# A change to a kernel

A Trainium2 kernel in raw Bass. Each change is traced through the code before it is run; then its result is given, and at the end why.

## The inputs

From the reference program:

~~~python
kernel_name = 'mk_seq_preln_d1_jaxref_r8_8a84ef'
~~~

The reference program's inputs, by name, type and shape:

~~~text
L0_attn_x: float32 [8, 512, 128]
L0_attn_W_qkv: float32 [384, 128]
L0_attn_b_qkv: float32 [384]
L0_attn_W_proj: float32 [128, 128]
L0_attn_b_proj: float32 [128]
L0_ffn_Wg: float32 [128, 8]
L0_ffn_alpha: float32 [8]
L0_ffn_ln_w: float32 [8, 128]
L0_ffn_ln_b: float32 [8, 128]
L0_ffn_fc1_w: float32 [8, 128, 512]
L0_ffn_fc1_b: float32 [8, 512]
L0_ffn_fc2_w: float32 [8, 512, 128]
L0_ffn_fc2_b: float32 [8, 128]
~~~

## The kernel

This version passes the check below. Parts that the changes do not touch are left out, as marked.

~~~python
import math
from contextlib import ExitStack
import numpy as np
import concourse.bass as bass
from concourse import mybir
F32, BF16, U32, I32 = mybir.dt.float32, mybir.dt.bfloat16, mybir.dt.uint32, mybir.dt.int32
ALU = mybir.AluOpType
ACT = mybir.ActivationFunctionType
AX = mybir.AxisListType
P = 128
EPS = 1e-5
NEG = -3.0e38
PARTS = 3
PART_STEP = (0, 2, 3)
STACKED = ((0, 0, 0, 1, 1, 2), (0, 1, 2, 0, 1, 0))
PRODUCTS = len(STACKED[0])
MAX_ROW = P - PARTS
K1, K2 = MAX_ROW, MAX_ROW + PARTS
HPG = 4
BANKFUL = ((4, 1), (3, 1), (2, 2), (1, 4))
UNIT = tuple((blocks, tuple(range(h, h + n))) for blocks, n in BANKFUL for h in range(0, HPG, n))
UNITS = len(UNIT)
ROW_END = tuple(max(u for u in range(UNITS) if UNIT[u][0] == blocks) for blocks in (4, 3, 2, 1))
PV_ORDER = tuple(sorted(range(len(ROW_END)), key=lambda row: ROW_END[row]))
LAG = 24
PV_LAG = 7
FRONT = {"ln_stats": 1, "ln_agg": 3, "xnT": 8, "q": 10, "k": 13, "v": 30}
APPLY = (6, 6, 6, 6)
SPLIT = ((11, 12, 13, 15), (14, 15, 16, 18))
SECOND_HALF = 23
GROUP = {"max_parts": 11, "maxT": 17}
BACK = {"residual": 25, "o_load": 42, "o_invert": 50, "o_spread": 57, "o_scale": 61,
        "proj": 64}
ROUTE = (("acc_store", 99), ("r_stats1", 100), ("r_agg1", 103), ("r_xf", 107), ("r_stats2", 108), ("xfT", 109),
         ("r_agg2", 112), ("gate", 114), ("r_z", 116), ("r_top", 118), ("r_exp", 119), ("r_copy", 119),
         ("r_comb", 122), ("rank", 124))
DISPATCH = 127
SLOTS = 6
P_RING = 12
CAP = 4096
REGION = CAP + 512
TILE = 512
ROW = 132
ID, GATE = 128, 129
EARLY, EARLY_BATCHES = 5, 6
TILES = 23
Z_RING, W_RING = 4, 3
AUX = 8
def build(nc, x, wqT, wkT, wvT, bq, bk, bv, wpT, bp, wg, alpha, wpack, out):
    B, T, C = x.shape
    E = wg.shape[1]
    F = 4 * C
    D = 8
    H = C // D
    NT = T // P
    NG = H // HPG
    G = B * NG
    NK = F // P
    SCALE = float(D) ** -0.5
    extra = {}
    def at(n, *stage):
        extra.setdefault(n, []).append(stage)
# ... lines 63 to 67 left out
            at(n + APPLY[tile], "ln_apply", b, tile)
# ... lines 69 to 103 left out
    MISC = ("xnT", "q", "k", "v", "maxT", "proj", "xfT", "gate", "rank")
    schedule, unread = [], []
    def read_misc():
        while unread:
            schedule.append(("read", unread.pop()))
    def add(*stages):
        for s in stages:
            if s[0] in MISC:
                read_misc()
                unread.append(s)
            schedule.append(s)
# ... lines 115 to 121 left out
    END = G * UNITS + LAG
# ... lines 123 to 129 left out
        if 0 <= pg < G and pu in ROW_END:
            add(("pv", pg, ROW_END.index(pu)))
        add(*extra.pop(n, []))
    rest = sorted(extra.items())
    late = [s for n, stages in rest for s in stages]
    LATE = {6: {"r_top": 0, "r_exp": 0, "r_copy": 0, "r_comb": 1, "rank": 2, "dispatch": 3},
            7: {"o_load": 2, "o_invert": 4, "o_spread": 5, "o_scale": 7, "proj": 8, "acc_store": 9, "r_stats1": 9,
                "r_agg1": 9, "r_xf": 9, "r_stats2": 9, "xfT": 10, "r_agg2": 9, "gate": 11, "r_z": 11, "r_top": 12,
                "r_exp": 12, "r_copy": 12, "r_comb": 12, "rank": 13, "dispatch": 14}}
    LATE_TABLE = 14
    placed = {}
    for s in late:
        place = LATE_TABLE if s[0] in ("table", "pad_rows") else LATE[s[1]][s[0]]
        placed.setdefault(place, []).append(s)
    add(("load", 0), ("load", 1), ("turn_z", 0))
    for i in range(TILES + 1):
        for place in range(3):
            read_misc()
            if place == 0 and i < TILES:
                add(("fc1", i))
                if i + 2 < TILES and i + 2 != EARLY and i + 2 != EARLY + 1:
                    add(("load", i + 2))
            if place == 1:
                if i + 1 < TILES and i + 1 != EARLY:
                    add(("turn_z", i + 1))
# ... lines 155 to 158 left out
            add(*placed.pop(3 * i + place, []))
        if i == EARLY - 1:
            read_misc()
            add(("load", EARLY), ("load", EARLY + 1), ("turn_z", EARLY))
    read_misc()
    assert not placed
    misc_no = {}
    for s in schedule:
        if s[0] in MISC:
            misc_no[s] = len(misc_no)
# ... lines 169 to 174 left out
    with ExitStack() as ctx:
        def sb(name, shape, dt=F32, life=ctx):
            return life.enter_context(nc.sbuf_tensor(name, shape, dt))
        def sem(name):
            return ctx.enter_context(nc.semaphore(name))
        slots = ctx.enter_context(nc.psum_tensor("slots", [P, SLOTS, 512], F32))
        acc_bank = ctx.enter_context(nc.psum_tensor("acc_bank", [P, 512], F32))
        misc = ctx.enter_context(nc.psum_tensor("misc", [P, 512], F32))
        ident = sb("ident", [P, P])
# ... lines 184 to 188 left out
        expert_ids = sb("expert_ids", [P, 2 * NT, E])
        tri_b = sb("tri_b", [P, P], BF16)
        ones_b = sb("ones_b", [P, P], BF16)
        token_ids = sb("token_ids", [P, B * NT], I32)
        steps_i = sb("steps_i", [P, E], I32)
        multiples = sb("multiples", [P, E])
        tiles_i = sb("tiles_i", [P, TILES], I32)
        tiles_f = sb("tiles_f", [P, TILES])
        upto = sb("upto", [P, E, E])
        region = sb("region", [P, E])
        blank = sb("blank", [P, TILE // P, ROW])
# ... lines 200 to 206 left out
        xt = sb("xt", [P, B * NT, C])
# ... lines 208 to 213 left out
        xfT = sb("xfT", [P, T])
# ... lines 215 to 226 left out
        base = sb("base", [P, E])
# ... lines 228 to 230 left out
        pos = sb("pos", [P, 2, 2 * NT], U32)
        ends = sb("ends", [P, E], I32)
        counts = sb("counts", [P, E])
        over = sb("over", [P, E, E])
        whole = sb("whole", [P, E])
        through = sb("through", [P, E])
        ahead = sb("ahead", [P, E])
# ... lines 238 to 244 left out
        o_dram = nc.dram_tensor("o_dram", [B, NG, P, T], F32, kind="Internal").ap()
        inv_dram = nc.dram_tensor("inv_dram", [B, H, T], F32, kind="Internal").ap()
        z_dram = nc.dram_tensor("z_dram", [E * REGION + TILE, ROW], F32, kind="Internal").ap()
        acc_dram = nc.dram_tensor("acc_dram", [B * T + TILE, C], F32, kind="Internal").ap()
        with ExitStack() as attention:
            def sb_a(name, shape, dt=F32):
                return sb(name, shape, dt, attention)
# ... lines 252 to 266 left out
            o_inv = sb_a("o_inv", [P, T])
        z_in = sb("z_in", [P, Z_RING, TILE // P, ROW])
        w_in = sb("w_in", [P, W_RING, F + NK * C + AUX])
        hdnT = sb("hdnT", [P, 2, TILE])
        hidden = sb("hidden", [P, 2, NK, TILE])
        yT = sb("yT", [P, 2, TILE])
        y = sb("y", [P, 2, TILE // P, C])
        s_x = [sem(f"s_x{b}") for b in range(B)]
        s_wqkv, s_wp, s_small = (sem(n) for n in ("s_wqkv", "s_wp", "s_small"))
        s_pool = sem("s_pool")
# ... lines 277 to 287 left out
        s_free = sem("s_free")
# ... lines 289 to 303 left out
        s_sel, s_pos, s_copy, s_table = sem("s_sel"), sem("s_pos"), sem("s_copy"), sem("s_table")
        s_blank, s_rows, s_ends = sem("s_blank"), sem("s_rows"), sem("s_ends")
        s_disp = [sem(f"s_disp{j}") for j in range(2)]
        s_acc = [sem(f"s_acc{j}") for j in range(2)]
        s_zin = [sem(f"s_zin{j}") for j in range(Z_RING)]
        s_win = [sem(f"s_win{j}") for j in range(W_RING)]
        s_tz, s_hdn, s_h, s_gelu = sem("s_tz"), sem("s_hdn"), sem("s_h"), sem("s_gelu")
        s_y, s_yT, s_ty, s_ys = sem("s_y"), sem("s_yT"), sem("s_ty"), sem("s_ys")
        s_add = sem("s_add")
        s_out = sem("s_out")
        def wait(eng, semaphore, value):
            if value > 0:
                eng.wait_ge(semaphore, value)
        def unit_of(n):
            g, u = divmod(n, UNITS)
            blocks, heads = UNIT[u]
            return g, u, blocks * P, heads
        def columns(n, slot):
            _, _, w, heads = unit_of(n)
            return slots[:, slot, 0:len(heads) * w].rearrange("p (h w) -> p h w", w=w)
        def probs_of(n):
            _, _, w, heads = unit_of(n)
            return probs[:, n % P_RING, 0:len(heads) * w].rearrange("p (h w) -> p h w", w=w)
        def wait_slot(eng, stage):
            i = slot_no[stage]
            if i >= SLOTS:
                kind, n = fills[i - SLOTS]
                wait(eng, s_max if kind == "pass1" else s_exp, n + 1)
            return i % SLOTS
        def wait_filled(eng, stage):
            wait(eng, s_fill, misc_no[stage] + 1)
        def list_of(i):
            return int(i >= EARLY)
        def weights(i):
            return w_in[:, i % W_RING, :]
        def aux(i, column):
            first = F + NK * C + column
            return w_in[:, i % W_RING, first:first + 1]
        block = ctx.enter_context(nc.Block())
        def walk(handlers, fills_misc=False):
            for s in schedule:
                if s[0] == "read" and not fills_misc:
                    s = s[1]
                elif s[0] in MISC and not fills_misc:
                    continue
                if s[0] in handlers:
                    handlers[s[0]](*s[1:])
        @block.sync
        def _(sp):
            def load_x(b):
                sp.dma_start(xt[:, NT * b:NT * b + NT, :],
                             x[b].rearrange("(n p) c -> p n c", p=P)).then_inc(s_x[b], 16)
# ... lines 356 to 384 left out
            def store_max(g):
                b, hg = divmod(g, NG)
                wait(sp, s_free, misc_no[("maxT", g)] + 1)
                sp.dma_start(stack[0][b % 2][MAX_ROW:K2, HPG * hg:HPG * hg + HPG, :], max_rows[:, g % 2, :])\
                  .then_inc(s_mrow[g % 2], 16)
            def store_o(g):
                b, hg = divmod(g, NG)
                wait(sp, s_pvout, g + 1)
                sp.dma_start(o_dram[b, hg], oT[:, g % 2, :]).then_inc(s_ostore[g % 2], 16)
# ... lines 394 to 402 left out
            def store_inverse(b):
                wait(sp, s_inv, b + 1)
                sp.dma_start(inv_dram[b].rearrange("h (a t) -> (h a) t", t=H * T // P), sums[:, :])\
                  .then_inc(s_invst, 16)
            def spread_inverse(b):
                sp.wait_ge(s_invst, 16 * (b + 1))
                wait(sp, s_on, b)
                sp.dma_start(o_inv[:, :], inv_dram[b].rearrange("h (a t) -> h a t", a=1).broadcast_to([H, D, T]))\
                  .then_inc(s_invload, 16)
            def init_rows():
                sp.wait_ge(s_blank, 1)
                sp.dma_start(z_dram[E * REGION:E * REGION + TILE, :].rearrange("(p n) w -> p n w", p=P), blank[:, :, :])\
                  .then_inc(s_rows, 16)
                sp.dma_start(acc_dram[B * T:B * T + TILE, :].rearrange("(p n) c -> p n c", p=P),
                             blank[:, :, 0:C]).then_inc(s_acc[0], 16)
            def pad_rows():
                sp.wait_ge(s_ends, 1)
                for e in range(E):
                    end = sp.value_load(ends[0:1, e:e + 1], min_val=REGION * e, max_val=REGION * e + CAP)
                    sp.dma_start(z_dram[bass.ds(end, TILE), :].rearrange("(p n) w -> p n w", p=P), blank[:, :, :])\
                      .then_inc(s_rows, 16)
            def store_acc(b):
                wait(sp, s_free, misc_no[("proj", b)] + 1)
                sp.dma_start(acc_dram[T * b:T * b + T, :].rearrange("(n p) c -> p n c", p=P),
                             xt[:, NT * b:NT * b + NT, :]).then_inc(s_acc[int(b >= EARLY_BATCHES)], 16)
            def load_tile(i):
                late = list_of(i)
                sp.wait_ge(s_table, late + 1)
                for j in range(2):
                    sp.wait_ge(s_disp[j], 16 * 2 * NT * (B if late else EARLY_BATCHES) // 2)
                if late:
                    sp.wait_ge(s_rows, 16 * (E + 1))
                row = sp.value_load(table[0:1, 0, i:i + 1], min_val=0, max_val=E * REGION)
                expert = sp.value_load(table[0:1, 1, i:i + 1], min_val=0, max_val=E - 1)
                wait(sp, s_add, 64 * (i + 1 - Z_RING))
                sp.dma_start(z_in[:, i % Z_RING, :, :],
                             z_dram[bass.ds(row, TILE), :].rearrange("(p n) w -> p n w", p=P))\
                  .then_inc(s_zin[i % Z_RING], 16)
                wait(sp, s_y, i + 1 - W_RING)
                wait(sp, s_yT, i + 1 - W_RING)
                sp.dma_start(weights(i), wpack[bass.ds(expert, 1), :, :].rearrange("a p w -> (a p) w"))\
                  .then_inc(s_win[i % W_RING], 16)
            walk({"stack": stack_up, "init_ones": init_ones, "load_x": load_x, "maxT": store_max, "o_store": store_o,
                  "o_load": load_o, "o_invert": store_inverse, "o_spread": spread_inverse, "init_rows": init_rows, "pad_rows": pad_rows,
                  "acc_store": store_acc, "load": load_tile})
            sp.wait_ge(s_add, 64 * TILES)
            sp.dma_start(out.rearrange("b (p n) c -> (b p) (n c)", p=16),
                         acc_dram[0:B * T, :].rearrange("(p n) c -> p (n c)", p=16 * B)).then_inc(s_out, 16)
            sp.wait_ge(s_out, 16)
        @block.tensor
        def _(pe):
            def claim(stage):
                wait(pe, s_free, misc_no[stage])
            def transpose_tiles(stage, src):
                for n in range(NT):
                    mm = pe.transpose(misc[:, n * P:n * P + P], src[:, n, :], ident[:, :])
                mm.then_inc(s_fill, 1)
# ... lines 460 to 465 left out
            def project(b, i, name):
                claim((name, b))
                pe.wait_ge(s_wqkv, 16 * 6)
                pe.matmul(misc[:, :], wqkv_s[:, i, :], xnT[:, :], start=True, stop=True).then_inc(s_fill, 1)
# ... lines 470 to 534 left out
            def turn_xf(b):
                claim(("xfT", b))
                wait(pe, s_xf, b + 1)
                transpose_tiles(("xfT", b), xf)
# ... lines 539 to 557 left out
            def turn_z(i):
                if i == 0:
                    wait(pe, s_exp, G * UNITS)
                pe.wait_ge(s_zin[i % Z_RING], 16 * (i // Z_RING + 1))
                wait(pe, s_hdn, i)
                for n in range(TILE // P):
                    mm = pe.transpose(slots[:, NK, n * P:n * P + P], z_in[:, i % Z_RING, n, 0:C], ident[:, :])
                mm.then_inc(s_tz, 1)
            def fc1(i):
                pe.wait_ge(s_win[i % W_RING], 16 * (i // W_RING + 1))
                wait(pe, s_hdn, i + 1)
                for k in range(NK):
                    wait(pe, s_gelu, NK * (i - 1) + k + 1)
                    pe.matmul(slots[:, k, :], weights(i)[:, k * P:k * P + P], hdnT[:, i % 2, :], start=True, stop=True)\
                      .then_inc(s_h, 1)
            def fc2(i):
                if i == 0:
                    wait(pe, s_pvout, G)
                wait(pe, s_yT, i)
                for k in range(NK):
                    wait(pe, s_gelu, NK * i + k + 1)
                    mm = pe.matmul(acc_bank[:, :], weights(i)[:, F + k * C:F + k * C + C], hidden[:, i % 2, k, :],
                                   start=k == 0, stop=k == NK - 1)
                mm.then_inc(s_y, 1)
            def turn_y(i):
                wait(pe, s_yT, i + 1)
                wait(pe, s_ys, i)
                for n in range(TILE // P):
                    mm = pe.transpose(slots[:, NK + 1, n * P:n * P + P], yT[:, i % 2, n * P:n * P + P], ident[:, :])
                mm.then_inc(s_ty, 1)
            walk({"xnT": turn_xn, "q": lambda b: project(b, 0, "q"), "k": lambda b: project(b, 1, "k"),
                  "v": project_v, "pass1": pass1, "pass2": pass2, "pv": pv, "maxT": turn_max,
# ... lines 590 to 592 left out
        def _(act):
            def copy_misc(stage, dst):
                wait_filled(act, stage)
                act.activation(dst, misc[:, :], ACT.Copy).then_inc(s_free, 1)
            def turn_xn(b):
                copy_misc(("xnT", b), xnT[:, :])
            def biased(b, i, name):
                wait_filled(act, (name, b))
                if b > 0:
                    wait(act, s_split, split_no[("split", b - 1, i, 3)] + 1)
                act.activation(qk32[:, i, :], misc[:, :], ACT.Identity, bias=bqk_s[:, i:i + 1]).then_inc(s_free, 1)
            def split(b, i, step):
                if step == 0 and b > 0:
                    for half in range(2):
                        act.wait_ge(s_stack[i][(b - 1) % 2][half], 16 * PRODUCTS * ((b - 1) // 2 + 1))
                if step == 0:
                    wait(act, s_free, misc_no[(("q", b), ("k", b))[i]] + 1)
                if step % 2 == 0:
                    wait(act, s_split, split_no[("split", b, i, step)])
                    act.activation(parts[:, i, step // 2, :], qk32[:, i, :], ACT.Copy).then_inc(s_split, 1)
            def pass2(n):
                slot = slot_no[("pass2", n)] % SLOTS
                wait(act, s_pass2, n + 1)
                if n >= P_RING:
                    old_g, old_u = divmod(n - P_RING, UNITS)
                    row = NT - UNIT[old_u][0]
                    wait(act, s_pv, NT * old_g + PV_ORDER.index(row) + 1)
                act.activation(probs_of(n), columns(n, slot), ACT.Exp, scale=SCALE).then_inc(s_exp, 1)
            def pv_out(g):
                wait(act, s_pv, NT * (g + 1))
                wait(act, s_ostore[g % 2], 16 * (g // 2))
                act.activation(oT[:, g % 2, :], acc_bank[:, :], ACT.Copy).then_inc(s_pvout, 1)
            def copy_z(b):
                wait(act, s_z, b + 1)
                act.activation(z[:, b % 2, 1, :, 0:C], z[:, b % 2, 0, :, 0:C], ACT.Copy).then_inc(s_copy, 1)
            def turn_z(i):
                wait(act, s_tz, i + 1)
                act.wait_ge(s_win[i % W_RING], 16 * (i // W_RING + 1))
                wait(act, s_h, NK * (i - 1))
                act.activation(hdnT[:, i % 2, :], slots[:, NK, :], ACT.Identity, scale=aux(i, 0), bias=aux(i, 1))\
                   .then_inc(s_hdn, 1)
            def fc1(i):
                wait(act, s_y, i - 1)
                for k in range(NK):
                    wait(act, s_h, NK * i + k + 1)
                    act.activation(hidden[:, i % 2, k, :], slots[:, k, :], ACT.Gelu_apprx_tanh, bias=aux(i, 2 + k))\
                       .then_inc(s_gelu, 1)
            walk({"xnT": turn_xn, "q": lambda b: biased(b, 0, "q"), "k": lambda b: biased(b, 1, "k"),
                  "split": split, "pass2": pass2, "pv_out": pv_out,
                  "xfT": lambda b: copy_misc(("xfT", b), xfT[:, :]),
                  "r_copy": copy_z, "turn_z": turn_z, "fc1": fc1})
        @block.vector
        def _(dve):
            chain = [0]
            def link(ins):
                ins.then_inc(s_ln, 1)
                chain[0] += 1
                dve.wait_ge(s_ln, chain[0])
# ... lines 651 to 670 left out
            def ln_stats(b):
                dve.wait_ge(s_x[b], 16)
                variance(xt[:, NT * b:NT * b + NT, :])
# ... lines 674 to 709 left out
            def invert(b):
                wait(dve, s_sums, 16 * (b + 1))
                dve.reciprocal(sums[:, :], sums[:, :]).then_inc(s_inv, 1)
            def scale_o(b):
                wait(dve, s_oload, 16 * (b + 1))
                wait(dve, s_invload, 16 * (b + 1))
                dve.tensor_tensor(onT[:, :], onT[:, :], o_inv[:, :], ALU.mult).then_inc(s_on, 1)
# ... lines 717 to 722 left out
            def stats1(b):
                wait(dve, s_free, misc_no[("proj", b)] + 1)
                variance(xt[:, NT * b:NT * b + NT, :])
            def make_xf(b):
                if b > 0:
                    wait_filled(dve, ("xfT", b - 1))
                normalise(xf, xt[:, NT * b:NT * b + NT, :]).then_inc(s_xf, 1)
            def stats2(b):
                dve.wait_ge(s_xf, b + 1)
                variance(xf)
            def make_z(b):
                wait(dve, s_disp[b % 2], 16 * 2 * NT * (b // 2))
                normalise(z[:, b % 2, 0, :, 0:C], xf).then_inc(s_z, 1)
            def gate(b):
                wait_filled(dve, ("gate", b))
                dve.tensor_copy(gate_in[:, :, :], misc[:, 0:NT * E].rearrange("p (n e) -> p n e", e=E))\
                   .then_inc(s_free, 1)
# ... lines 740 to 759 left out
            def combine(b):
# ... lines 761 to 768 left out
                                       ALU.mult))
                link(dve.tensor_reduce(alpha_of[:, :, :].rearrange("p j n -> p (j n)"), by_alpha[:, :, :], AX.X, ALU.add))
                for j in range(2):
                    dve.tensor_copy(z[:, b % 2, j, :, ID].bitcast(I32), token_ids[:, NT * b:NT * b + NT])
                    last = dve.tensor_tensor(z[:, b % 2, j, :, GATE], alpha_of[:, j, :], gates[:, :, j], ALU.mult)
                last.then_inc(s_comb, 1)
            def put_places(b):
                wait_filled(dve, ("rank", b))
                if b == 0:
                    link(dve.tensor_copy(base[:, :], region[:, :]))
                link(dve.tensor_tensor(place_of[:, :, :], misc[:, 0:NT * E].rearrange("p (n e) -> p n e", e=E),
                                       base[:, :].rearrange("p (a e) -> p a e", a=1).broadcast_to([P, NT, E]), ALU.add))
                dve.tensor_tensor(base[:, :], misc[:, NT * E:NT * E + E], base[:, :], ALU.add).then_inc(s_free, 1)
                for j in range(2):
                    last = dve.tensor_tensor(by_place[:, j, :, :], pick[:, j, :, :], place_of[:, :, :], ALU.mult)
                link(last)
                link(dve.tensor_reduce(pos_f[:, :], by_place[:, :, :, :].rearrange("p j n e -> p (j n) e"), AX.X, ALU.add))
                dve.tensor_copy(pos[:, b % 2, :], pos_f[:, :]).then_inc(s_pos, 1)
            def make_table(late):
                t0, t1 = (EARLY, TILES) if late else (0, EARLY)
                n = t1 - t0
                def row(a):
                    return a[:, :].rearrange("p (a e) -> p a e", a=1)
                def column(a):
                    return a.rearrange("p (t a) -> p t a", a=1)
                dve.wait_ge(s_free, misc_no[("rank", B - 1 if late else EARLY_BATCHES - 1)] + 1)
                if late:
                    dve.tensor_copy(ends[:, :], base[:, :]).then_inc(s_ends, 1)
                link(dve.tensor_tensor(counts[:, :], base[:, :], region[:, :], ALU.subtract))
                link(dve.tensor_tensor(over[:, :, :], column(counts[:, :]).broadcast_to([P, E, E]),
                                       row(multiples).broadcast_to([P, E, E]), ALU.is_gt if late else ALU.is_ge))
                if not late:
                    link(dve.tensor_reduce(whole[:, :], over[:, :, 1:E], AX.X, ALU.add))
                    link(dve.tensor_scalar(ahead[:, :], counts[:, :], float(CAP), None, ALU.is_ge))
                    link(dve.tensor_tensor(whole[:, :], whole[:, :], ahead[:, :], ALU.add))
                else:
                    link(dve.tensor_reduce(whole[:, :], over[:, :, :], AX.X, ALU.add))
                    link(dve.tensor_tensor(whole[:, :], whole[:, :], used[:, :], ALU.subtract))
                link(dve.tensor_tensor(over[:, :, :], row(whole).broadcast_to([P, E, E]), upto[:, :, :], ALU.mult))
                link(dve.tensor_reduce(through[:, :], over[:, :, :], AX.X, ALU.add))
                link(dve.tensor_tensor(ahead[:, :], through[:, :], whole[:, :], ALU.subtract))
                link(dve.tensor_scalar(start_at[:, :], ahead[:, :], -float(TILE), None, ALU.mult))
                link(dve.tensor_tensor(start_at[:, :], start_at[:, :], region[:, :], ALU.add))
# ... lines 812 to 833 left out
            def fc2(i):
                wait(dve, s_y, i + 1)
                wait(dve, s_ty, i - 1)
                dve.tensor_scalar(yT[:, i % 2, :], acc_bank[:, :], aux(i, 6), None, ALU.add).then_inc(s_yT, 1)
            def turn_y(i):
                wait(dve, s_ty, i + 1)
                wait(dve, s_add, 64 * (i - 1))
                dve.tensor_tensor(y[:, i % 2, :, :], slots[:, NK + 1, :].rearrange("p (n c) -> p n c", c=C),
                                  z_in[:, i % Z_RING, :, GATE:GATE + 1].broadcast_to([P, TILE // P, C]), ALU.mult)\
                   .then_inc(s_ys, 1)
            walk({"ln_stats": ln_stats, "ln_agg": aggregate, "ln_apply": ln_apply, "split": split, "v": put_v,
                  "pass1": pass1, "maxT": turn_max, "o_invert": invert, "o_scale": scale_o, "proj": project_out,
                  "r_stats1": stats1, "r_agg1": aggregate, "r_xf": make_xf, "r_stats2": stats2,
                  "r_agg2": aggregate, "r_z": make_z, "gate": gate, "r_top": top_two,
                  "r_comb": combine, "rank": put_places, "table": make_table, "fc2": fc2, "turn_y": turn_y})
        @block.gpsimd
        def _(pool):
            steps = [0]
            def link(ins):
                ins.then_inc(s_pool, 1)
                steps[0] += 1
                pool.wait_ge(s_pool, steps[0])
# ... lines 856 to 870 left out
            def rsqrt(*_):
                variance_no[0] += 1
                wait(pool, s_var, variance_no[0])
                pool.tensor_tensor(rstd[:, :], var_eps[:, :], minus_half[:, :], ALU.pow).then_inc(s_rstd, 1)
            def second_gate(b):
                wait(pool, s_diff, b + 1)
                pool.tensor_tensor(second[:, :], euler[:, :], diff[:, :], ALU.pow).then_inc(s_second, 1)
            def init_stacks():
                pool.wait_ge(s_xn, 1)
                pool.memset(stack[1][0][0:MAX_ROW, :, :].bitcast(F32), 0.0).then_inc(s_zero[1][0], 1)
            def init_second():
                for i in range(2):
                    pool.memset(stack[i][1][0:MAX_ROW, :, :].bitcast(F32), 0.0).then_inc(s_zero[i][1], 1)
            def init_v(*_):
                link(pool.memset(v1[:, :, :, :, :].rearrange("p i n h d -> p (i n h) d"), 0.0))
                pool.memset(v1[:, :, :, :, D:D + 1].rearrange("p i n h d -> p (i n h) d"), 1.0).then_inc(s_vinit, 1)
                pool.wait_ge(s_vinit, 1)
            def init_experts():
                link(pool.iota(ids_i[:, :], pattern=[[0, 2 * NT], [1, E]], base=0, channel_multiplier=0))
                link(pool.tensor_copy(expert_ids[:, :, :].rearrange("p n e -> p (n e)"), ids_i[:, :]))
                link(pool.iota(token_ids[:, :], pattern=[[P, B * NT]], base=0, channel_multiplier=1))
                link(pool.iota(steps_i[:, :], pattern=[[TILE, E]], base=0, channel_multiplier=0))
                link(pool.tensor_copy(multiples[:, :], steps_i[:, :]))
                link(pool.iota(tiles_i[:, :], pattern=[[1, TILES]], base=0, channel_multiplier=0))
                link(pool.tensor_copy(tiles_f[:, :], tiles_i[:, :]))
                link(pool.iota(steps_i[:, :], pattern=[[REGION, E]], base=0, channel_multiplier=0))
                link(pool.tensor_copy(region[:, :], steps_i[:, :]))
                link(pool.memset(upto[:, :, :], 1.0))
                pool.affine_select(out=upto[:, :, :], in_=upto[:, :, :], compare_op=ALU.is_ge, fill=0.0, base=0,
                                   pattern=[[1, E], [-1, E]], channel_multiplier=0).then_inc(s_ids, 1)
            def init_blank():
                link(pool.memset(blank[:, :, :], 0.0))
                link(pool.memset(z[:, :, :, :, GATE + 1:ROW].rearrange("p b j n w -> p (b j n) w"), 0.0))
                pool.iota(blank[:, :, ID].bitcast(I32), pattern=[[1, TILE // P]], base=B * T,
                          channel_multiplier=TILE // P).then_inc(s_blank, 1)
            def dispatch(b, i):
                j, n = divmod(i, NT)
                wait(pool, s_pos, b + 1)
                wait(pool, s_comb, b + 1)
                wait(pool, s_copy if j else s_z, b + 1)
                pool.indirect_dma_start(out=z_dram[:, :],
                                        out_offset=bass.IndirectOffsetOnAxis(ap=pos[:, b % 2, i:i + 1], axis=0),
                                        in_=z[:, b % 2, j, n, :], in_offset=None).then_inc(s_disp[b % 2], 16)
# ... lines 914 to 944 left out
                                   .broadcast_to([P, NT, C]), ALU.add).then_inc(s_resid, 1)
            def turn_y(i):
                wait(pool, s_ys, i + 1)
                if i in (0, EARLY):
                    pool.wait_ge(s_acc[list_of(i)], 16 * (B - EARLY_BATCHES if list_of(i) else EARLY_BATCHES + 1))
                wait(pool, s_add, 64 * i)
                for n in range(TILE // P):
                    pool.indirect_dma_start(out=acc_dram[:, :],
                                            out_offset=bass.IndirectOffsetOnAxis(
                                                ap=z_in[:, i % Z_RING, n, ID:ID + 1].bitcast(U32), axis=0),
                                            in_=y[:, i % 2, n, :], in_offset=None, compute_op=ALU.add)\
                        .then_inc(s_add, 16)
            walk({"init_stacks": init_stacks, "init_second": init_second, "init_v": init_v, "init_experts": init_experts,
                  "init_blank": init_blank, "dispatch": dispatch, "turn_y": turn_y, "ln_agg": rsqrt, "r_agg1": rsqrt, "r_agg2": rsqrt, "split": split, "max_parts": split_max,
                  "pass2": pass2, "residual": residual, "r_exp": second_gate})
NAMES = ("x", "wqT", "wkT", "wvT", "bq", "bk", "bv", "wpT", "bp", "wg", "alpha", "wpack")
def kernel(L0_attn_x, L0_attn_W_qkv, L0_attn_b_qkv, L0_attn_W_proj, L0_attn_b_proj, L0_ffn_Wg, L0_ffn_alpha,
# ... lines 962 to 967 left out
    C = w_qkv.shape[1]
    E, F = _np.shape(L0_ffn_fc1_b)
# ... lines 970 to 982 left out
    for name, value in zip(NAMES, values):
        a = _np.ascontiguousarray(value)
        arrays[f"in_{name}"] = a
        args.append(nc.dram_tensor(f"in_{name}", a.shape, _mybir.dt.from_np(a.dtype), kind="ExternalInput").ap())
    out = nc.dram_tensor("out", arrays["in_x"].shape, _mybir.dt.float32, kind="ExternalOutput").ap()
# ... lines 988 to 991 left out
~~~

## The check

Each version is built for the chip and then run in the instruction-level simulator with its race detector on. The run must end, and the outputs must be finite and agree with the reference within bounds. A version can fail by a data race, a semaphore race, a deadlock, NaN or inf, wrong values, a read of memory that it has not written, or a refusal by the build. The simulator fills memory that was never written with NaN and refuses most reads of bytes that still belong to an earlier tile.

## Change 1, to the kernel above

~~~diff
--- before.py
+++ after.py
@@ -29,23 +29,24 @@
 SPLIT = ((11, 12, 13, 15), (14, 15, 16, 18))
 SECOND_HALF = 23
 GROUP = {"max_parts": 11, "maxT": 17}
-BACK = {"residual": 25, "o_load": 42, "o_invert": 50, "o_spread": 57, "o_scale": 61,
+BACK = {"residual": 25, "o_load": 43, "o_invert": 50, "o_spread": 57, "o_scale": 61,
         "proj": 64}
-ROUTE = (("acc_store", 99), ("r_stats1", 100), ("r_agg1", 103), ("r_xf", 107), ("r_stats2", 108), ("xfT", 109),
+ROUTE = (("r_stats1", 100), ("r_agg1", 103), ("r_xf", 107), ("r_stats2", 108), ("xfT", 109),
          ("r_agg2", 112), ("gate", 114), ("r_z", 116), ("r_top", 118), ("r_exp", 119), ("r_copy", 119),
          ("r_comb", 122), ("rank", 124))
 DISPATCH = 127
 SLOTS = 6
 P_RING = 12
 CAP = 4096
-REGION = CAP + 512
-TILE = 512
+TILE = 256
+REGION = CAP + TILE
 ROW = 132
 ID, GATE = 128, 129
-EARLY, EARLY_BATCHES = 5, 6
-TILES = 23
-Z_RING, W_RING = 4, 3
+EARLY, EARLY_BATCHES = 17, 6
+TILES = 39
+Z_RING, W_RING, Y_RING = 6, 4, 3
 AUX = 8
+AHEAD = 3
 def build(nc, x, wqT, wkT, wvT, bq, bk, bv, wpT, bp, wg, alpha, wpack, out):
     B, T, C = x.shape
     E = wg.shape[1]
@@ -130,25 +131,26 @@
         if 0 <= pg < G and pu in ROW_END:
             add(("pv", pg, ROW_END.index(pu)))
         add(*extra.pop(n, []))
+    add(*(("load", i) for i in range(AHEAD)))
     rest = sorted(extra.items())
     late = [s for n, stages in rest for s in stages]
-    LATE = {6: {"r_top": 0, "r_exp": 0, "r_copy": 0, "r_comb": 1, "rank": 2, "dispatch": 3},
-            7: {"o_load": 2, "o_invert": 4, "o_spread": 5, "o_scale": 7, "proj": 8, "acc_store": 9, "r_stats1": 9,
-                "r_agg1": 9, "r_xf": 9, "r_stats2": 9, "xfT": 10, "r_agg2": 9, "gate": 11, "r_z": 11, "r_top": 12,
-                "r_exp": 12, "r_copy": 12, "r_comb": 12, "rank": 13, "dispatch": 14}}
-    LATE_TABLE = 14
+    LATE = {6: {"r_top": 0, "r_exp": 0, "r_copy": 0, "r_comb": 1, "rank": 3, "dispatch": 4},
+            7: {"o_load": 0, "o_invert": 3, "o_spread": 5, "o_scale": 9, "proj": 10, "r_stats1": 11,
+                "r_agg1": 11, "r_xf": 13, "r_stats2": 13, "xfT": 14, "r_agg2": 13, "gate": 16, "r_z": 16, "r_top": 17,
+                "r_exp": 18, "r_copy": 18, "r_comb": 19, "rank": 21, "dispatch": 22}}
+    LATE_TABLE = 22
     placed = {}
     for s in late:
         place = LATE_TABLE if s[0] in ("table", "pad_rows") else LATE[s[1]][s[0]]
         placed.setdefault(place, []).append(s)
-    add(("load", 0), ("load", 1), ("turn_z", 0))
+    add(("turn_z", 0))
     for i in range(TILES + 1):
         for place in range(3):
             read_misc()
             if place == 0 and i < TILES:
                 add(("fc1", i))
-                if i + 2 < TILES and i + 2 != EARLY and i + 2 != EARLY + 1:
-                    add(("load", i + 2))
+                if i + AHEAD < TILES and not EARLY <= i + AHEAD < EARLY + AHEAD:
+                    add(("load", i + AHEAD))
             if place == 1:
                 if i + 1 < TILES and i + 1 != EARLY:
                     add(("turn_z", i + 1))
@@ -159,9 +161,10 @@
             add(*placed.pop(3 * i + place, []))
         if i == EARLY - 1:
             read_misc()
-            add(("load", EARLY), ("load", EARLY + 1), ("turn_z", EARLY))
+            add(*(("load", EARLY + m) for m in range(AHEAD)), ("turn_z", EARLY))
     read_misc()
     assert not placed
+    add(*(("y_load", b) for b in range(B)), *(("out", b) for b in range(B)))
     misc_no = {}
     for s in schedule:
         if s[0] in MISC:
@@ -189,9 +192,9 @@
         expert_ids = sb("expert_ids", [P, 2 * NT, E])
         tri_b = sb("tri_b", [P, P], BF16)
         ones_b = sb("ones_b", [P, P], BF16)
-        token_ids = sb("token_ids", [P, B * NT], I32)
-        steps_i = sb("steps_i", [P, E], I32)
-        multiples = sb("multiples", [P, E])
+        token_ids = sb("token_ids", [P, 2, B * NT], I32)
+        steps_i = sb("steps_i", [P, CAP // TILE], I32)
+        multiples = sb("multiples", [P, CAP // TILE])
         tiles_i = sb("tiles_i", [P, TILES], I32)
         tiles_f = sb("tiles_f", [P, TILES])
         upto = sb("upto", [P, E, E])
@@ -231,7 +234,8 @@
         pos = sb("pos", [P, 2, 2 * NT], U32)
         ends = sb("ends", [P, E], I32)
         counts = sb("counts", [P, E])
-        over = sb("over", [P, E, E])
+        over = sb("over", [P, E, CAP // TILE])
+        summed = sb("summed", [P, E, E])
         whole = sb("whole", [P, E])
         through = sb("through", [P, E])
         ahead = sb("ahead", [P, E])
@@ -245,7 +249,7 @@
         o_dram = nc.dram_tensor("o_dram", [B, NG, P, T], F32, kind="Internal").ap()
         inv_dram = nc.dram_tensor("inv_dram", [B, H, T], F32, kind="Internal").ap()
         z_dram = nc.dram_tensor("z_dram", [E * REGION + TILE, ROW], F32, kind="Internal").ap()
-        acc_dram = nc.dram_tensor("acc_dram", [B * T + TILE, C], F32, kind="Internal").ap()
+        y_dram = nc.dram_tensor("y_dram", [2 * B * T + TILE, C], F32, kind="Internal").ap()
         with ExitStack() as attention:
             def sb_a(name, shape, dt=F32):
                 return sb(name, shape, dt, attention)
@@ -267,10 +271,12 @@
             o_inv = sb_a("o_inv", [P, T])
         z_in = sb("z_in", [P, Z_RING, TILE // P, ROW])
         w_in = sb("w_in", [P, W_RING, F + NK * C + AUX])
+        y_in = sb("y_in", [P, B, NT, 2 * C])
+        pair = sb("pair", [P, 2, NT, C])
         hdnT = sb("hdnT", [P, 2, TILE])
         hidden = sb("hidden", [P, 2, NK, TILE])
         yT = sb("yT", [P, 2, TILE])
-        y = sb("y", [P, 2, TILE // P, C])
+        y = sb("y", [P, Y_RING, TILE // P, C])
         s_x = [sem(f"s_x{b}") for b in range(B)]
         s_wqkv, s_wp, s_small = (sem(n) for n in ("s_wqkv", "s_wp", "s_small"))
         s_pool = sem("s_pool")
@@ -304,12 +310,13 @@
         s_sel, s_pos, s_copy, s_table = sem("s_sel"), sem("s_pos"), sem("s_copy"), sem("s_table")
         s_blank, s_rows, s_ends = sem("s_blank"), sem("s_rows"), sem("s_ends")
         s_disp = [sem(f"s_disp{j}") for j in range(2)]
-        s_acc = [sem(f"s_acc{j}") for j in range(2)]
+        s_yin = [sem(f"s_yin{b}") for b in range(B)]
+        s_sum = sem("s_sum")
         s_zin = [sem(f"s_zin{j}") for j in range(Z_RING)]
         s_win = [sem(f"s_win{j}") for j in range(W_RING)]
         s_tz, s_hdn, s_h, s_gelu = sem("s_tz"), sem("s_hdn"), sem("s_h"), sem("s_gelu")
         s_y, s_yT, s_ty, s_ys = sem("s_y"), sem("s_yT"), sem("s_ty"), sem("s_ys")
-        s_add = sem("s_add")
+        s_add = [sem(f"s_add{j}") for j in range(Y_RING)]
         s_out = sem("s_out")
         def wait(eng, semaphore, value):
             if value > 0:
@@ -330,12 +337,16 @@
                 kind, n = fills[i - SLOTS]
                 wait(eng, s_max if kind == "pass1" else s_exp, n + 1)
             return i % SLOTS
+        def wait_added(eng, i):
+            eng.wait_ge(s_add[i % Y_RING], 32 * (i // Y_RING + 1))
         def wait_filled(eng, stage):
             wait(eng, s_fill, misc_no[stage] + 1)
         def list_of(i):
             return int(i >= EARLY)
         def weights(i):
             return w_in[:, i % W_RING, :]
+        def half(bank, i):
+            return bank[:, TILE * (i % 2):TILE * (i % 2) + TILE]
         def aux(i, column):
             first = F + NK * C + column
             return w_in[:, i % W_RING, first:first + 1]
@@ -413,18 +424,21 @@
                 sp.wait_ge(s_blank, 1)
                 sp.dma_start(z_dram[E * REGION:E * REGION + TILE, :].rearrange("(p n) w -> p n w", p=P), blank[:, :, :])\
                   .then_inc(s_rows, 16)
-                sp.dma_start(acc_dram[B * T:B * T + TILE, :].rearrange("(p n) c -> p n c", p=P),
-                             blank[:, :, 0:C]).then_inc(s_acc[0], 16)
             def pad_rows():
                 sp.wait_ge(s_ends, 1)
                 for e in range(E):
                     end = sp.value_load(ends[0:1, e:e + 1], min_val=REGION * e, max_val=REGION * e + CAP)
                     sp.dma_start(z_dram[bass.ds(end, TILE), :].rearrange("(p n) w -> p n w", p=P), blank[:, :, :])\
                       .then_inc(s_rows, 16)
-            def store_acc(b):
-                wait(sp, s_free, misc_no[("proj", b)] + 1)
-                sp.dma_start(acc_dram[T * b:T * b + T, :].rearrange("(n p) c -> p n c", p=P),
-                             xt[:, NT * b:NT * b + NT, :]).then_inc(s_acc[int(b >= EARLY_BATCHES)], 16)
+            def load_y(b):
+                for i in range(TILES - Y_RING, TILES):
+                    wait_added(sp, i)
+                sp.dma_start(y_in[:, b, :, :], y_dram[2 * T * b:2 * T * b + 2 * T, :]
+                             .rearrange("(n p j) c -> p n (j c)", p=P, j=2)).then_inc(s_yin[b], 16)
+            def store_out(b):
+                wait(sp, s_sum, b + 1)
+                sp.dma_start(out[b].rearrange("(n p) c -> p n c", p=P), xt[:, NT * b:NT * b + NT, :])\
+                  .then_inc(s_out, 16)
             def load_tile(i):
                 late = list_of(i)
                 sp.wait_ge(s_table, late + 1)
@@ -434,7 +448,8 @@
                     sp.wait_ge(s_rows, 16 * (E + 1))
                 row = sp.value_load(table[0:1, 0, i:i + 1], min_val=0, max_val=E * REGION)
                 expert = sp.value_load(table[0:1, 1, i:i + 1], min_val=0, max_val=E - 1)
-                wait(sp, s_add, 64 * (i + 1 - Z_RING))
+                if i >= Z_RING:
+                    wait_added(sp, i - Z_RING)
                 sp.dma_start(z_in[:, i % Z_RING, :, :],
                              z_dram[bass.ds(row, TILE), :].rearrange("(p n) w -> p n w", p=P))\
                   .then_inc(s_zin[i % Z_RING], 16)
@@ -444,11 +459,8 @@
                   .then_inc(s_win[i % W_RING], 16)
             walk({"stack": stack_up, "init_ones": init_ones, "load_x": load_x, "maxT": store_max, "o_store": store_o,
                   "o_load": load_o, "o_invert": store_inverse, "o_spread": spread_inverse, "init_rows": init_rows, "pad_rows": pad_rows,
-                  "acc_store": store_acc, "load": load_tile})
-            sp.wait_ge(s_add, 64 * TILES)
-            sp.dma_start(out.rearrange("b (p n) c -> (b p) (n c)", p=16),
-                         acc_dram[0:B * T, :].rearrange("(p n) c -> p (n c)", p=16 * B)).then_inc(s_out, 16)
-            sp.wait_ge(s_out, 16)
+                  "load": load_tile, "y_load": load_y, "out": store_out})
+            sp.wait_ge(s_out, 16 * B)
         @block.tensor
         def _(pe):
             def claim(stage):
@@ -559,31 +571,31 @@
                 if i == 0:
                     wait(pe, s_exp, G * UNITS)
                 pe.wait_ge(s_zin[i % Z_RING], 16 * (i // Z_RING + 1))
-                wait(pe, s_hdn, i)
+                wait(pe, s_hdn, i - 1)
                 for n in range(TILE // P):
-                    mm = pe.transpose(slots[:, NK, n * P:n * P + P], z_in[:, i % Z_RING, n, 0:C], ident[:, :])
+                    mm = pe.transpose(half(slots[:, NK, :], i)[:, n * P:n * P + P], z_in[:, i % Z_RING, n, 0:C], ident[:, :])
                 mm.then_inc(s_tz, 1)
             def fc1(i):
                 pe.wait_ge(s_win[i % W_RING], 16 * (i // W_RING + 1))
                 wait(pe, s_hdn, i + 1)
                 for k in range(NK):
-                    wait(pe, s_gelu, NK * (i - 1) + k + 1)
-                    pe.matmul(slots[:, k, :], weights(i)[:, k * P:k * P + P], hdnT[:, i % 2, :], start=True, stop=True)\
+                    wait(pe, s_gelu, NK * (i - 2) + k + 1)
+                    pe.matmul(half(slots[:, k, :], i), weights(i)[:, k * P:k * P + P], hdnT[:, i % 2, :], start=True, stop=True)\
                       .then_inc(s_h, 1)
             def fc2(i):
                 if i == 0:
                     wait(pe, s_pvout, G)
-                wait(pe, s_yT, i)
+                wait(pe, s_yT, i - 1)
                 for k in range(NK):
                     wait(pe, s_gelu, NK * i + k + 1)
-                    mm = pe.matmul(acc_bank[:, :], weights(i)[:, F + k * C:F + k * C + C], hidden[:, i % 2, k, :],
+                    mm = pe.matmul(half(acc_bank[:, :], i), weights(i)[:, F + k * C:F + k * C + C], hidden[:, i % 2, k, :],
                                    start=k == 0, stop=k == NK - 1)
                 mm.then_inc(s_y, 1)
             def turn_y(i):
                 wait(pe, s_yT, i + 1)
-                wait(pe, s_ys, i)
+                wait(pe, s_ys, i - 1)
                 for n in range(TILE // P):
-                    mm = pe.transpose(slots[:, NK + 1, n * P:n * P + P], yT[:, i % 2, n * P:n * P + P], ident[:, :])
+                    mm = pe.transpose(half(slots[:, NK + 1, :], i)[:, n * P:n * P + P], yT[:, i % 2, n * P:n * P + P], ident[:, :])
                 mm.then_inc(s_ty, 1)
             walk({"xnT": turn_xn, "q": lambda b: project(b, 0, "q"), "k": lambda b: project(b, 1, "k"),
                   "v": project_v, "pass1": pass1, "pass2": pass2, "pv": pv, "maxT": turn_max,
@@ -629,13 +641,13 @@
                 wait(act, s_tz, i + 1)
                 act.wait_ge(s_win[i % W_RING], 16 * (i // W_RING + 1))
                 wait(act, s_h, NK * (i - 1))
-                act.activation(hdnT[:, i % 2, :], slots[:, NK, :], ACT.Identity, scale=aux(i, 0), bias=aux(i, 1))\
+                act.activation(hdnT[:, i % 2, :], half(slots[:, NK, :], i), ACT.Identity, scale=aux(i, 0), bias=aux(i, 1))\
                    .then_inc(s_hdn, 1)
             def fc1(i):
                 wait(act, s_y, i - 1)
                 for k in range(NK):
                     wait(act, s_h, NK * i + k + 1)
-                    act.activation(hidden[:, i % 2, k, :], slots[:, k, :], ACT.Gelu_apprx_tanh, bias=aux(i, 2 + k))\
+                    act.activation(hidden[:, i % 2, k, :], half(slots[:, k, :], i), ACT.Gelu_apprx_tanh, bias=aux(i, 2 + k))\
                        .then_inc(s_gelu, 1)
             walk({"xnT": turn_xn, "q": lambda b: biased(b, 0, "q"), "k": lambda b: biased(b, 1, "k"),
                   "split": split, "pass2": pass2, "pv_out": pv_out,
@@ -769,7 +781,7 @@
                                        ALU.mult))
                 link(dve.tensor_reduce(alpha_of[:, :, :].rearrange("p j n -> p (j n)"), by_alpha[:, :, :], AX.X, ALU.add))
                 for j in range(2):
-                    dve.tensor_copy(z[:, b % 2, j, :, ID].bitcast(I32), token_ids[:, NT * b:NT * b + NT])
+                    dve.tensor_copy(z[:, b % 2, j, :, ID].bitcast(I32), token_ids[:, j, NT * b:NT * b + NT])
                     last = dve.tensor_tensor(z[:, b % 2, j, :, GATE], alpha_of[:, j, :], gates[:, :, j], ALU.mult)
                 last.then_inc(s_comb, 1)
             def put_places(b):
@@ -795,17 +807,17 @@
                 if late:
                     dve.tensor_copy(ends[:, :], base[:, :]).then_inc(s_ends, 1)
                 link(dve.tensor_tensor(counts[:, :], base[:, :], region[:, :], ALU.subtract))
-                link(dve.tensor_tensor(over[:, :, :], column(counts[:, :]).broadcast_to([P, E, E]),
-                                       row(multiples).broadcast_to([P, E, E]), ALU.is_gt if late else ALU.is_ge))
+                link(dve.tensor_tensor(over[:, :, :], column(counts[:, :]).broadcast_to([P, E, CAP // TILE]),
+                                       row(multiples).broadcast_to([P, E, CAP // TILE]), ALU.is_gt if late else ALU.is_ge))
                 if not late:
-                    link(dve.tensor_reduce(whole[:, :], over[:, :, 1:E], AX.X, ALU.add))
+                    link(dve.tensor_reduce(whole[:, :], over[:, :, 1:CAP // TILE], AX.X, ALU.add))
                     link(dve.tensor_scalar(ahead[:, :], counts[:, :], float(CAP), None, ALU.is_ge))
                     link(dve.tensor_tensor(whole[:, :], whole[:, :], ahead[:, :], ALU.add))
                 else:
                     link(dve.tensor_reduce(whole[:, :], over[:, :, :], AX.X, ALU.add))
                     link(dve.tensor_tensor(whole[:, :], whole[:, :], used[:, :], ALU.subtract))
-                link(dve.tensor_tensor(over[:, :, :], row(whole).broadcast_to([P, E, E]), upto[:, :, :], ALU.mult))
-                link(dve.tensor_reduce(through[:, :], over[:, :, :], AX.X, ALU.add))
+                link(dve.tensor_tensor(summed[:, :, :], row(whole).broadcast_to([P, E, E]), upto[:, :, :], ALU.mult))
+                link(dve.tensor_reduce(through[:, :], summed[:, :, :], AX.X, ALU.add))
                 link(dve.tensor_tensor(ahead[:, :], through[:, :], whole[:, :], ALU.subtract))
                 link(dve.tensor_scalar(start_at[:, :], ahead[:, :], -float(TILE), None, ALU.mult))
                 link(dve.tensor_tensor(start_at[:, :], start_at[:, :], region[:, :], ALU.add))
@@ -834,14 +846,20 @@
             def fc2(i):
                 wait(dve, s_y, i + 1)
                 wait(dve, s_ty, i - 1)
-                dve.tensor_scalar(yT[:, i % 2, :], acc_bank[:, :], aux(i, 6), None, ALU.add).then_inc(s_yT, 1)
+                dve.tensor_scalar(yT[:, i % 2, :], half(acc_bank[:, :], i), aux(i, 6), None, ALU.add).then_inc(s_yT, 1)
             def turn_y(i):
                 wait(dve, s_ty, i + 1)
-                wait(dve, s_add, 64 * (i - 1))
-                dve.tensor_tensor(y[:, i % 2, :, :], slots[:, NK + 1, :].rearrange("p (n c) -> p n c", c=C),
+                if i >= Y_RING:
+                    wait_added(dve, i - Y_RING)
+                dve.tensor_tensor(y[:, i % Y_RING, :, :], half(slots[:, NK + 1, :], i).rearrange("p (n c) -> p n c", c=C),
                                   z_in[:, i % Z_RING, :, GATE:GATE + 1].broadcast_to([P, TILE // P, C]), ALU.mult)\
                    .then_inc(s_ys, 1)
-            walk({"ln_stats": ln_stats, "ln_agg": aggregate, "ln_apply": ln_apply, "split": split, "v": put_v,
+            def sum_y(b):
+                dve.wait_ge(s_yin[b], 16)
+                link(dve.tensor_tensor(pair[:, b % 2, :, :], y_in[:, b, :, 0:C], y_in[:, b, :, C:2 * C], ALU.add))
+                tile = xt[:, NT * b:NT * b + NT, :]
+                dve.tensor_tensor(tile, pair[:, b % 2, :, :], tile, ALU.add).then_inc(s_sum, 1)
+            walk({"y_load": sum_y, "ln_stats": ln_stats, "ln_agg": aggregate, "ln_apply": ln_apply, "split": split, "v": put_v,
                   "pass1": pass1, "maxT": turn_max, "o_invert": invert, "o_scale": scale_o, "proj": project_out,
                   "r_stats1": stats1, "r_agg1": aggregate, "r_xf": make_xf, "r_stats2": stats2,
                   "r_agg2": aggregate, "r_z": make_z, "gate": gate, "r_top": top_two,
@@ -888,20 +906,20 @@
             def init_experts():
                 link(pool.iota(ids_i[:, :], pattern=[[0, 2 * NT], [1, E]], base=0, channel_multiplier=0))
                 link(pool.tensor_copy(expert_ids[:, :, :].rearrange("p n e -> p (n e)"), ids_i[:, :]))
-                link(pool.iota(token_ids[:, :], pattern=[[P, B * NT]], base=0, channel_multiplier=1))
-                link(pool.iota(steps_i[:, :], pattern=[[TILE, E]], base=0, channel_multiplier=0))
+                link(pool.iota(token_ids[:, :, :], pattern=[[1, 2], [2 * P, B * NT]], base=0, channel_multiplier=2))
+                link(pool.iota(steps_i[:, :], pattern=[[TILE, CAP // TILE]], base=0, channel_multiplier=0))
                 link(pool.tensor_copy(multiples[:, :], steps_i[:, :]))
                 link(pool.iota(tiles_i[:, :], pattern=[[1, TILES]], base=0, channel_multiplier=0))
                 link(pool.tensor_copy(tiles_f[:, :], tiles_i[:, :]))
-                link(pool.iota(steps_i[:, :], pattern=[[REGION, E]], base=0, channel_multiplier=0))
-                link(pool.tensor_copy(region[:, :], steps_i[:, :]))
+                link(pool.iota(steps_i[:, 0:E], pattern=[[REGION, E]], base=0, channel_multiplier=0))
+                link(pool.tensor_copy(region[:, :], steps_i[:, 0:E]))
                 link(pool.memset(upto[:, :, :], 1.0))
                 pool.affine_select(out=upto[:, :, :], in_=upto[:, :, :], compare_op=ALU.is_ge, fill=0.0, base=0,
                                    pattern=[[1, E], [-1, E]], channel_multiplier=0).then_inc(s_ids, 1)
             def init_blank():
                 link(pool.memset(blank[:, :, :], 0.0))
                 link(pool.memset(z[:, :, :, :, GATE + 1:ROW].rearrange("p b j n w -> p (b j n) w"), 0.0))
-                pool.iota(blank[:, :, ID].bitcast(I32), pattern=[[1, TILE // P]], base=B * T,
+                pool.iota(blank[:, :, ID].bitcast(I32), pattern=[[1, TILE // P]], base=2 * B * T,
                           channel_multiplier=TILE // P).then_inc(s_blank, 1)
             def dispatch(b, i):
                 j, n = divmod(i, NT)
@@ -945,15 +963,12 @@
                                    .broadcast_to([P, NT, C]), ALU.add).then_inc(s_resid, 1)
             def turn_y(i):
                 wait(pool, s_ys, i + 1)
-                if i in (0, EARLY):
-                    pool.wait_ge(s_acc[list_of(i)], 16 * (B - EARLY_BATCHES if list_of(i) else EARLY_BATCHES + 1))
-                wait(pool, s_add, 64 * i)
                 for n in range(TILE // P):
-                    pool.indirect_dma_start(out=acc_dram[:, :],
+                    pool.indirect_dma_start(out=y_dram[:, :],
                                             out_offset=bass.IndirectOffsetOnAxis(
                                                 ap=z_in[:, i % Z_RING, n, ID:ID + 1].bitcast(U32), axis=0),
-                                            in_=y[:, i % 2, n, :], in_offset=None, compute_op=ALU.add)\
-                        .then_inc(s_add, 16)
+                                            in_=y[:, i % Y_RING, n, :], in_offset=None)\
+                        .then_inc(s_add[i % Y_RING], 16)
             walk({"init_stacks": init_stacks, "init_second": init_second, "init_v": init_v, "init_experts": init_experts,
                   "init_blank": init_blank, "dispatch": dispatch, "turn_y": turn_y, "ln_agg": rsqrt, "r_agg1": rsqrt, "r_agg2": rsqrt, "split": split, "max_parts": split_max,
                   "pass2": pass2, "residual": residual, "r_exp": second_gate})
~~~

### Trace

1. The diff in order.
 - Constants: TILE 512→256, REGION = 4352, EARLY 17, TILES 39, rings Z 6, W 4, Y 3, AHEAD 3; `acc_store` removed.
 - Schedule: first loads 0..2, new LATE places, load lookahead 3, final `y_load`/`out` stages.
 - SBUF: `token_ids` [P,2,32], `steps_i`/`multiples`/`over` 16 wide, new `summed`, `y_in`, `pair`, `y` ring 3.
 - DRAM: `y_dram` replaces `acc_dram`.
 - Semaphores: `s_acc` removed; `s_yin[b]`, `s_sum` and three `s_add` added.
 - SP: `load_y`, `store_out`, `wait_added`.
 - PE, ACT, DVE: half-bank tiles with PE waits one tile looser.
 - DVE: table widths, `sum_y`. Pool: iotas, plain scatter, per-tile wait removed.

2. Tile counts. With P=128, T=512, B=8, E=8, the early six batches give 6144 assignments. Remainders are at most 8*255 = 2040, leaving 4104, and 4104/256 = 16.03, so at least 17 full tiles exist. EARLY = 17 holds. In total (8192+2040)/256 = 39.97, so 39 suffices. The same arithmetic gives the old 5 and 23.

3. Table widths. `multiples` holds 0,256,...,3840. Early: columns 1..15 with `is_ge` plus `counts >= CAP` gives floor(c/256). Late: 16 columns with `is_gt` gives ceil, at most 16. `over` is [P,8,16]; the 8x8 product moved to `summed`. `steps_i[:, 0:E]` is rewritten after a linked copy. The rest of `make_table` is left out.

4. Row ids. The iota gives j + 256m + 2p, which is 2*token + j. `load_y` splits rows as n*256 + 2p + j, matching. The 1024 rows per batch fill `y_in[:, b]` of [P,4,256]. Blank ids run 8192..8447 and `y_dram` has 8448 rows. Every token writes both its rows, so no real row stays unwritten.

5. PE against ACT in bank 4. `turn_z(i)` now waits only `s_hdn >= i-1` while ACT could read the other half for tile i-1. Does a PSUM collision follow? The Trainium skill's PSUM page says disjoint columns of one bank still collide. But PE ran `fc1(i-1)` first, which waits `s_hdn >= i`. Tile i-1 was read by then, also at i = 17, where `turn_z(17)` follows iteration 16.

6. Banks 0..3. `fc1(i)` waits `s_gelu >= 4(i-2)+k+1`, so gelu(i-1) is not named. It also waits `s_hdn >= i+1`. ACT runs gelu(i-1) in `fc1(i-1)` before `turn_z(i)`, and its queue is strict FIFO. For i=1: `s_hdn` 2 comes after four gelus of tile 0. The bank is free of readers.

7. Bank 5. PE `turn_y(i)` waits `s_yT >= i+1`. DVE increments this in `fc2(i)`, behind DVE `turn_y(i-1)` if that stage precedes it. The lines placing fc2 and turn_y are left out; the loop to TILES+1 fits turn_y for tile i-1 in iteration i. With that order, acc_bank also closes: PE `turn_y(i-1)`, waiting `s_yT >= i`, stands before `fc2(i)`.

8. `start=True` clears bits over a whole bank. The other half's group has finished before each new one starts, so no partial sum is lost.

9. `s_add`. Each tile makes 2 DMAs of 16, hence 32. Tile 0 brings `s_add[0]` to 32, tile 3 to 64, tile 36 to 416. DVE `turn_y(3)` waits 32 before producing y(3), and Pool scatters tile 3 only after `s_ys >= 4`. So increments of tiles 0 and 3 never mix. `load_y` waits 416 on each of the three. SP's wait for tile i-6 before reusing `z_in` covers the id and gate readers too.

10. Weight ring. `load(i)` waits `s_y` and `s_yT` at i-3, so fc2(i-4) and its bias read are over. Load 19, issued after iteration 16, needs 16, reached in iteration 15. Load i+3 in iteration i needs fc2(i-1), which does not need any later SP stage of that iteration. Nothing cyclic appears: `o_spread` is at place 5, `o_scale` 9, `proj` 10.

11. LATE order for batch 7: proj 10, read at 11 with stats; xf and stats2 at 13; xfT 14; gate 16; top 17; comb 19; rank 21; table and dispatch 22. Early iterations reach place 50, so late loads come afterwards.

12. The tail. `sum_y` links the pair add before its reader, and pair slots alternate. `store_out` waits `s_sum >= b+1`. The final wait is 128 = 16*8.

13. Scatter order. The removed `wait(pool, s_add, 64 * i)` serialised tiles. Real rows are unique over all tiles. Dump rows are not: unused tiles near the end all name 8192..8447, and padded partial tiles name a prefix of them. Up to three tiles can be in flight, and the DMA page says nothing orders such DMAs. All write gate 0 times a finite value, that is zero, and nobody reads those rows, so values stand. This is a real unordered write pair on paper; whether it is reported depends on whether indirect rows are followed. The passing `dispatch` already sends unordered scatters declared on all of `z_dram[:, :]`, so the declared whole tensor is not treated as a conflict.

14. Space. Tail buffers total 6336+16512+32768+4096+2048+8192+2048+3072 = 75072 bytes against 49504, placed over released attention buffers. The attention sizes are left out, so neither the total nor which attention bytes `w_in` slot 3, `hdnT` and `hidden` now overlay can be formed.

15. Weighing. The counts, ids, rings and bank orders close. Two risks remain: dump-row overlap as a race, and the aliasing of unseen attention buffers by early loads or by batch 7's `o_inv`. The riskiest new access with a closing line is the half-bank write of `fc1`, closed by `wait(pe, s_hdn, i + 1)`. The forecast is a pass, with a data race the leading alternative.

Verdict before the run: it passes the check (chance of passing: 60 in 100).

### Result

The version failed with a data race.

~~~text
RaceCondition: Single-core race (core 0)
WRITE(y_dram) without proper synchronization with prior op WRITE(y_dram) that updates s_add0 to 208, but this WRITE only waited on s_add0 >= 192. Both are SDMA packets (numbered per (queue, engine) ring, over the whole run, in the order their producers registered them): prior is packet #100 on SWDGE queue 0 (qPoolDynamic) engine 3; current is packet #104 on SWDGE queue 0 (qPoolDynamic) engine 1: different SDMA engines of one queue, and nothing but a waited semaphore orders packets across engines. Remedy: wait the earlier DMA's semaphore before issuing the later one, or keep every packet of one [cut]
Prior Instruction I-12206 :  PL DMACopy out=[dt.float32@y_dram_set:[[128, 8448], [1, 128]]] in=[dt.float32@y_set:[[768, 128], [1, 128]], dt.uint32@z_in_set+128:[[1584, 128], [1, 1]], R[Pool_last_index_12204]] queue=qPoolDynamic mode=Copy oob_is_err=True cce_op=AluOpType.bypass single_packet=False ant_dge_precooked=False  update:S[s_add0]+=16
Current Instruction I-12220 :  PL DMACopy out=[dt.float32@y_dram_set:[[128, 8448], [1, 128]]] in=[dt.float32@y_set+512:[[768, 128], [1, 128]], dt.uint32@z_in_set+656:[[1584, 128], [1, 1]], R[Pool_last_index_12218]] queue=qPoolDynamic mode=Copy oob_is_err=True cce_op=AluOpType.bypass single_packet=False ant_dge_precooked=False  update:S[s_add2]+=16
~~~

## Trying a fix

Step 13 found it. I-12206 is tile 18's first scatter (208 = 6*32 + 16, `z_in` slot 0); I-12220 is tile 20's (slot 2, `s_add2`). The remedy text is cut. Pool `turn_y` must wait for the preceding tile within the late list, which alone holds dump rows.

~~~diff
--- before.py
+++ after.py
@@ -964,4 +964,6 @@
             def turn_y(i):
                 wait(pool, s_ys, i + 1)
+                if i > EARLY:
+                    wait_added(pool, i - 1)
                 for n in range(TILE // P):
                     pool.indirect_dma_start(out=y_dram[:, :],
~~~

From tile 18 on, Pool issues a tile's scatters only after both DMAs of the tile before have landed, and program order carries this to all earlier late tiles. Tiles 0 to 16 hold only unique real rows and keep their overlap. Within one tile the dump ids differ. Each wait names DMAs already issued, so no cycle arises. The remaining risk is a fault in the tail, such as `load_y` or `sum_y`, which the run had not yet reached. Chance of passing: 85 in 100.

The patched version passed the check.

The run confirms that waits among the late tiles clear the reported race and that nothing hidden behind it fails; the patched version was not run on a chip. The patch cures the fault but adds more order than needed: tiles 18 to 38 lose their overlap, full ones of real rows included. Dump rows of its own for each late tile, with ids past `base=2 * B * T` and a longer `y_dram`, would be another mend. It was not run. It would also need a blank block in `z_dram` for each unused tile, since `init_rows` writes only one, at `E * REGION`.

## Why change 1 failed

The message supplies the rule: only a waited semaphore orders packets across SDMA engines. Before the change `wait(pool, s_add, 64 * i)` supplied that order for every tile, shared padding rows included. With it gone, the scatters of tile 20 follow only DVE's `wait_added(dve, i - Y_RING)`, which names tile 17, so those of tile 18 may still be in flight. The message names no rows. That the two tiles share padding rows is inferred from `blank` and `pad_rows`, because the lines of `make_table` that give each tile its rows are left out. That tiles 0 to 17 scatter into the same `y_dram` without such a wait and pass agrees with it.

On a chip the values would stand by the code. Padding rows have gate 0 from `blank`, and `load_y` reads only rows 0 to 8191. Here only the checker objects; no chip run exists.

The trace in hindsight. The forecast was wrong. Step 13 found the right kind of write pair, calling it "a real unordered write pair on paper", then let it go. It argued that the passing `dispatch` "already sends unordered scatters declared on all of `z_dram[:, :]`", so "the declared whole tensor is not treated as a conflict".

That much is true, but it rules out only a checker that compares declared tensors. The `dispatch` scatters go to distinct rows, so a checker that follows the actual rows passes them too and still reports the shared padding rows. In the kernel before the change, tiles were kept apart, so that kernel offered no evidence that overlapping rows are tolerated. The harmless values settle the output, not the race check.

Step 15 then ranked this beside aliasing of unseen attention buffers, for which no printed line gave evidence. The counts in steps 2, 9 and 14 hold on recount. The patched version leaves tiles 0 to 17 as they were and orders each later tile behind the one before it; its pass is evidence that the aliasing was no fault to this check.

To carry over. When a change removes the wait between indirect scatters, list the destination rows that two tiles in flight can share, padding rows included. A dead row written twice without order is still a race to this checker, and unordered scatters to distinct rows elsewhere prove nothing about it.
